# Schedule constants for writing the second group's sorted order table and building its neighbour lists inside the main tile loop

A Trainium2 kernel in raw Bass, reviewed for correctness before it was run.

## The reference

~~~python
import numpy as np
import jax
import jax.numpy as jnp
def _softmax(x, axis=-1):
    return jax.nn.softmax(x, axis=axis)
def _gelu(x):
    return jax.nn.gelu(x, approximate=True)
def _silu(x):
    return jax.nn.silu(x)
def _sigmoid(x):
    return jax.nn.sigmoid(x)
def _layernorm(x, axis=-1, eps=1e-05):
    m = jnp.mean(x, axis=axis, keepdims=True)
    v = jnp.var(x, axis=axis, keepdims=True)
    return (x - m) / jnp.sqrt(v + eps)
def _scatter_add(tgt, idx, src, axis=0):
    return tgt.at[idx].add(src)
def _segment_sum(src, seg, n):
    return jax.ops.segment_sum(src, seg, n)
kernel_name = 'mk_adj_resnorm_d1_adj_r2_83be5f'
def setup_inputs(seed: int=0):
    np.random.seed(seed)
    _w = jnp.asarray
    def _rec_inputs():
        import jax
        import jax.numpy as jnp
        _gk = jax.random.key(seed)
        x = -0.0005207 + 1.001 * jax.random.normal(jax.random.fold_in(_gk, 1), (4096, 256), jnp.float32)
        _a = jax.random.bernoulli(jax.random.fold_in(_gk, 2), 0.000488281, (4096, 4096))
        _af = _a.astype(jnp.float32)
        adj = _af
        return (x, adj)
    x, adj = _rec_inputs()
    def _L0_gnn_setup():
        import jax, jax.numpy as jnp
        import numpy as np
        N = 2048
        INPUT_DIM = 256
        KEY_DIM = 64
        OUT_DIM = 256
        N_HEADS = 8
        def _xavier_normal(key, shape, gain):
            fan_in, fan_out = (shape[-2], shape[-1])
            std = gain * (2.0 / (fan_in + fan_out)) ** 0.5
            return jax.random.normal(key, shape, dtype=jnp.float32) * std
        key = jax.random.key(seed)
        kx, ka, kk, kq, kv, ko = jax.random.split(key, 6)
        gain = 2.0 ** 0.5
        node_matrix = jax.random.normal(kx, (N, INPUT_DIM), dtype=jnp.float32)
        adjacency_matrix = jax.random.randint(ka, (N, N), 0, 2).astype(jnp.float32)
        Wks = _xavier_normal(kk, (N_HEADS, INPUT_DIM, KEY_DIM), gain)
        Wqs = _xavier_normal(kq, (N_HEADS, INPUT_DIM, KEY_DIM), gain)
        Wvs = _xavier_normal(kv, (N_HEADS, INPUT_DIM, KEY_DIM), gain)
        Wo = _xavier_normal(ko, (N_HEADS, KEY_DIM, OUT_DIM), gain)
        return {'node_matrix': node_matrix, 'adjacency_matrix': adjacency_matrix, 'Wks': Wks, 'Wqs': Wqs, 'Wvs': Wvs, 'Wo': Wo}
    _L0_gnn_all = _L0_gnn_setup()
    _L0_gnn_in = {k: v for k, v in _L0_gnn_all.items() if k in ('Wks', 'Wqs', 'Wvs', 'Wo')}
    del _L0_gnn_all
    return {'x': x, 'adj': adj, 'L0_gnn_Wks': _L0_gnn_in['Wks'], 'L0_gnn_Wqs': _L0_gnn_in['Wqs'], 'L0_gnn_Wvs': _L0_gnn_in['Wvs'], 'L0_gnn_Wo': _L0_gnn_in['Wo']}
def reference(x, adj, L0_gnn_Wks, L0_gnn_Wqs, L0_gnn_Wvs, L0_gnn_Wo):
    import jax
    import jax.numpy as jnp
    def _L0_gnn_ref(node_matrix, adjacency_matrix, Wks, Wqs, Wvs, Wo):
        import jax, jax.numpy as jnp
        import numpy as np
        N = 2048
        INPUT_DIM = 256
        KEY_DIM = 64
        OUT_DIM = 256
        N_HEADS = 8
        def _xavier_normal(key, shape, gain):
            fan_in, fan_out = (shape[-2], shape[-1])
            std = gain * (2.0 / (fan_in + fan_out)) ** 0.5
            return jax.random.normal(key, shape, dtype=jnp.float32) * std
        n = adjacency_matrix.shape[0]
        adj = jnp.maximum(adjacency_matrix, jnp.eye(n, dtype=adjacency_matrix.dtype))
        keys = jnp.einsum('nj,hjk->hnk', node_matrix, Wks)
        queries = jnp.einsum('nj,hjk->hnk', node_matrix, Wqs)
        values = jnp.einsum('nj,hjk->hnk', node_matrix, Wvs)
        key_dim = Wks.shape[-1]
        atts = jnp.einsum('hqk,hmk->hqm', queries, keys) / key_dim ** 0.5
        atts = atts - 1e+16 * (1.0 - adj)[None, :, :]
        atts = jax.nn.softmax(atts, axis=-1)
        return jnp.einsum('hqm,hmk,hko->qo', atts, values, Wo)
    x = _layernorm(x + _L0_gnn_ref(x, adj, L0_gnn_Wks, L0_gnn_Wqs, L0_gnn_Wvs, L0_gnn_Wo), axis=-1)
    return x
_drawn_inputs = setup_inputs
def setup_inputs(seed=0):
    import zlib
    import numpy as np
    out = dict(_drawn_inputs(seed))
    spreads = {}
    factors = {}
    for name, (base, spread) in spreads.items():
        noise = np.random.default_rng([zlib.crc32(name.encode()), seed]).standard_normal(out[name].shape)
        drawn = base * np.exp(spread * noise) if base else spread * noise
        out[name] = jnp.asarray(drawn.astype(out[name].dtype))
    for name, factor in factors.items():
        out[name] = (out[name] * factor).astype(out[name].dtype)
    return out
~~~

## The kernel before

This version passed the check below.

Parts that the change does not touch are left out, as marked.

~~~python
import numpy as np
import concourse.bass as bass
from concourse import mybir
from contextlib import ExitStack
def graph_attention_resnorm_kernel(nc, x, adj, wks, wqs, wvs, wo, out):
    fp32 = mybir.dt.float32
    bf16 = mybir.dt.bfloat16
    i32 = mybir.dt.int32
    u32 = mybir.dt.uint32
    ALU = mybir.AluOpType
    ACT = mybir.ActivationFunctionType
    AX = mybir.AxisListType
    P = 128
    N, D = x.shape
    H, _, KD = wks.shape
    HK = H * KD
    T = N // P
    DC = D // P
    HC = HK // P
    EPS = 1e-5
    BIG = 1e16
    SCALE = float(KD) ** -0.5
    BANK = 512
    NB = N // BANK
    DIGITS = N // BANK
    KEY = BANK
    SEGS = 4
    SEG = BANK // SEGS
    LEVELS = 3
    BIAS = 127 * KEY
    NEAR = 16
    CAND = LEVELS * SEGS * 8
    GT = 16
    G = T // GT
    CAPS = [12, 5, 5, 4, 4, 4, 3, 3, 3, 3, 2, 2, 2, 2, 2, 1]
    LIMITS = [(0, 1, 12), (1, 3, 5), (3, 6, 4), (6, 10, 3), (10, 15, 2), (15, 16, 1)]
    ORDER = [15, 12, 7, 13, 3, 10, 2, 9, 11, 0, 14, 5, 4, 8, 1, 6] + [GT + i for i in (2, 11, 12, 8, 4, 3, 10, 13, 1, 7, 5, 6, 14, 9, 15, 0)]
    CAP = [CAPS[i % GT] for i in ORDER]
    SLOTS = 25
    def rooms():
        user = [-1] * SLOTS
        plan = []
        for t, c in enumerate(CAP):
            a = min(range(SLOTS - c + 1), key=lambda a: (max(user[a:a + c]), a))
            plan.append((a, max(user[a:a + c]) + 1))
            user[a:a + c] = [t] * c
        return plan
    ROOM = rooms()
    PIECE = 6
    WEIGHED = 3
    TURNS, TILES, SCANS, BATCH = 4, 8, 6, 3
    EARLY = TURNS * SCANS + 1
    BATCHES = [(a, min(BATCH, T - a)) for a in range(0, T, BATCH)]
    STEPS = 4 + 4 * LEVELS + 1 + 3 * BATCH + 3
    NBAD = 2 * len(BATCHES) + G * len(LIMITS)
    RING = 8
    SIDES = 4
    RESULTS = 6
    X_AHEAD = 2
    LAG = 7
    LATE_FROM = 1
    SORT_AT = 9
    ORDER_AT = 10
    ORDER_PARTS = 2
    LISTS_AT = 12
    HALF = N // 2
    kv = nc.dram_tensor("kv_table", (N, 2 * HK), fp32, kind="Internal").ap()
    order = nc.dram_tensor("order_table", (N, 1 + NEAR), i32, kind="Internal").ap()
    ctx = ExitStack()
    with ctx:
        def sb(name, shape, dt=fp32):
            return ctx.enter_context(nc.sbuf_tensor(name, shape, dt))
        def sem(name):
            return ctx.enter_context(nc.semaphore(name))
        ident = sb("ident", [P, P])
        digit = sb("digit", [P, DIGITS, P], bf16)
        column = sb("column", [2, BANK], bf16)
        column_lo = sb("column_lo", [1, BANK], bf16)
        ones2 = sb("ones2", [2, P], bf16)
        ones = sb("ones", [P, P], bf16)
        before = sb("before", [P, P], bf16)
        ones_f = sb("ones_f", [P, NEAR * GT])
        degrees = sb("degrees", [P, NEAR, GT])
        nodes = sb("nodes", [P, T], i32)
        w = sb("w", [P, DC, 3 * HK])
        wo_sb = sb("wo_sb", [P, HC, D])
        eps = sb("eps", [P, 1])
        adj_sb = sb("adj_sb", [P, 2, 2, HALF])
        row = sb("row", [P, SIDES, 2 * HK + D])
        xT = sb("xT", [P, 2, DC, P])
        arena = sb("arena", [P, SLOTS, 2 * HK])
        keys = sb("keys", [P, BATCH, SEGS * 8], i32)
        col = sb("col", [P, BATCH, SEGS * 8], i32)
        bits = sb("bits", [P, BATCH, SEGS * 8], i32)
        val = sb("val", [P, LEVELS + 1, BATCH, SEGS * 8])
        expo = sb("expo", [P, BATCH, SEGS * 8], i32)
        power = sb("power", [P, BATCH, SEGS * 8], i32)
        cand = sb("cand", [P, BATCH, CAND])
        cand2 = sb("cand2", [P, BATCH, CAND])
        top = sb("top", [P, BATCH, NEAR])
        listed = sb("listed", [P, BATCH, NEAR])
        rec = sb("rec", [P, T, 1 + NEAR], i32)
        degree = sb("degree", [P, T])
        onehot = sb("onehot", [P, NEAR, GT], bf16)
        place = sb("place", [P, NEAR, GT])
        base = sb("base", [P, 1])
        rank = sb("rank", [P, T], i32)
        srt = sb("srt", [P, T, 1 + NEAR], i32)
        near = sb("near", [P, T, 1 + NEAR], i32)
        mask = sb("mask", [P, T, NEAR])
        crowd = sb("crowd", [P, 2 * len(BATCHES)])
        excess = sb("excess", [P, G * len(LIMITS)])
        bad = sb("bad", [P, NBAD])
        flag = sb("flag", [P, 1], i32)
        spent = row[:].rearrange("p b c -> p (b c)")
        prod = spent[:, 0:PIECE * HK].rearrange("p (a c) -> p a c", c=HK)
        xq = spent[:, PIECE * HK:PIECE * HK + RING * D].rearrange("p (u d) -> p u d", d=D)
        lg = sb("lg", [P, SIDES, CAPS[0], H])
        pr = sb("pr", [P, SIDES, CAPS[0], H])
        mx = sb("mx", [P, SIDES, H])
        sm = sb("sm", [P, SIDES, H])
        inv = sb("inv", [P, SIDES, H])
        o_sb = sb("o_sb", [P, HK])
        oT_sb = sb("oT_sb", [P, HC, P])
        joined_sb = sb("joined_sb", [P, RESULTS, D])
        st = sb("st", [P, SIDES, 6])
        mv4 = sb("mv4", [P, SIDES, 2])
        lnv = sb("lnv", [P, SIDES, 1])
        rs4 = sb("rs4", [P, SIDES, 1])
        less = sb("less", [P, SIDES, 1])
        shift = sb("shift", [P, SIDES, 1])
        logits = adj_sb[:, 0, :, :].rearrange("p h m -> p (h m)")
        kT = adj_sb[0:KD, 1, :, :].rearrange("p h m -> p (h m)")
        spare = arena[:].rearrange("p a c -> p (a c)")
        taken = [0]
        def carve(shape):
            n = int(np.prod(shape[1:]))
            v = spare[0:shape[0], taken[0]:taken[0] + n]
            taken[0] += n
            return v.rearrange("p (a c) -> p a c", c=shape[2]) if len(shape) == 3 else v
        vh = carve([P, T, KD])
        res = carve([P, T, D])
        woh = carve([KD, D])
        k_nat = carve([P, 4, KD])
        wqh = carve([P, DC, KD])
        x_nat = carve([P, D])
        x_natT = carve([P, DC, P])
        qT = carve([KD, P])
        pT = carve([P, 2, BANK])
        o_n = carve([P, KD])
        oT = carve([KD, P])
        nmax = sb("nmax", [P, 1])
        rsum = sb("rsum", [P, 1])
        rinv = sb("rinv", [P, 1])
        stats = sb("stats", [P, 6])
        mv = sb("mv", [P, 2])
        std = sb("std", [P, 1])
        rstd = sb("rstd", [P, 1])
        banks = [ctx.enter_context(nc.psum_tensor(f"bank{i}", [P, BANK], fp32)) for i in range(8)]
        PACK, XT, KV = 0, 2, 4
        XQ_PS, OT_PS, Q_PS, O_PS, Y_PS = 2, 3, 4, 6, 7
        w_in = sem("w_in")
        wq_in = sem("wq_in")
        column_ok = sem("column_ok")
        column_in = sem("column_in")
        adj_used = sem("adj_used")
        kv_copied = sem("kv_copied")
        order_out = sem("order_out")
        order_in = sem("order_in")
        wo_in = sem("wo_in")
        flag_ok = sem("flag_ok")
        sparse_done = sem("sparse_done")
        ident_zero = sem("ident_zero")
        ident_ok = sem("ident_ok")
        before_zero = sem("before_zero")
        sort_consts = sem("sort_consts")
        arena_zero = sem("arena_zero")
        rank_ok = sem("rank_ok")
        near_ok = sem("near_ok")
        joined = sem("joined")
        reusable = sem("reusable")
        pv_ps = sem("pv_ps")
        normed = sem("normed")
        digits_ok = sem("digits_ok")
        diag_ok = sem("diag_ok")
        keys_ok = sem("keys_ok")
        packed = sem("packed")
        xT_ps = sem("xT_ps")
        xT_ok = sem("xT_ok")
        kv_ps = sem("kv_ps")
        onehot_ok = sem("onehot_ok")
        place_ps = sem("place_ps")
        xqT_ps = sem("xqT_ps")
        shifted = sem("shifted")
        xqT_ok = sem("xqT_ok")
        q_ps = sem("q_ps")
        weighted = sem("weighted")
        o_copied = sem("o_copied")
        oT_ps = sem("oT_ps")
        oT_copied = sem("oT_copied")
        y_ps = sem("y_ps")
        bad_ok = sem("bad_ok")
        bad_ps = sem("bad_ps")
        eps_ok = sem("eps_ok")
        exps = sem("exps")
        moments = sem("moments")
        ln_ok = sem("ln_ok")
        rs_ok = sem("rs_ok")
        less_ok = sem("less_ok")
        shift_ok = sem("shift_ok")
        base_ok = sem("base_ok")
        decoded = sem("decoded")
        named = sem("named")
        placed = sem("placed")
        mask_ok = sem("mask_ok")
        excess_ok = sem("excess_ok")
        scores = sem("scores")
        products = sem("products")
        masked = sem("masked")
        maxima = sem("maxima")
        sums = sem("sums")
        inverses = sem("inverses")
        probs = sem("probs")
        half_moments = sem("half_moments")
        bad_part = sem("bad_part")
        x_in = [sem(f"x_in{i}") for i in range(4)]
        adj_in = [sem(f"adj_in{i}") for i in range(2)]
        rows_out = [sem(f"rows_out{i}") for i in range(4)]
        kv_in = [sem(f"kv_in{i}") for i in range(RING)]
        xq_in = [sem(f"xq_in{i}") for i in range(RING)]
        given = [sem(f"given{i}") for i in range(RESULTS)]
        passed_sp = sem("passed_sp")
        passed_pe = sem("passed_pe")
        passed_dve = sem("passed_dve")
        passed_pool = sem("passed_pool")
        g_xT_ok = sem("g_xT_ok")
        g_q_ps = sem("g_q_ps")
        g_res_in = sem("g_res_in")
        g_head_in = sem("g_head_in")
        g_k_in = sem("g_k_in")
        g_kT_ps = sem("g_kT_ps")
        g_kT_ok = sem("g_kT_ok")
        g_q_in = sem("g_q_in")
        g_adj_in = sem("g_adj_in")
        g_qT_ps = sem("g_qT_ps")
        g_qT_ok = sem("g_qT_ok")
        g_diag = sem("g_diag")
        g_bias = sem("g_bias")
        g_s_ps = sem("g_s_ps")
        g_logits = sem("g_logits")
        g_max = sem("g_max")
        g_exp = sem("g_exp")
        g_rinv = sem("g_rinv")
        g_pT_ps = sem("g_pT_ps")
        g_pT_ok = sem("g_pT_ok")
        g_pv = sem("g_pv")
        g_o = sem("g_o")
        g_oT_ps = sem("g_oT_ps")
        g_oT_ok = sem("g_oT_ok")
        g_head_done = sem("g_head_done")
        g_res = sem("g_res")
        g_stats = sem("g_stats")
        g_mv = sem("g_mv")
        g_std = sem("g_std")
        g_rstd = sem("g_rstd")
# ... lines 266 to 363 left out
        def _(pool):
# ... lines 365 to 411 left out
            for t in range(T + LAG):
                if t + X_AHEAD < T:
                    fetch_x(t + X_AHEAD)
                if t < T:
                    fetch(t)
                if 0 <= t - ORDER_AT < ORDER_PARTS:
                    write_order(1, t - ORDER_AT, ORDER_PARTS)
                if t >= LAG:
                    give(t - LAG)
# ... lines 421 to 699 left out
        def _(dve):
# ... lines 701 to 878 left out
            for v in range(T + 3):
                t = late_tile(v)
                done = late_tile(v - 1)
                if v < T:
                    score(v)
                if v == LISTS_AT:
                    lists(1)
                if t is not None:
# ... lines 887 to 953 left out
_INS = ['x', 'adj', 'L0_gnn_Wks', 'L0_gnn_Wqs', 'L0_gnn_Wvs', 'L0_gnn_Wo']
def kernel(**inputs):
# ... lines 956 to 961 left out
    for name in _INS:
        a = _np.ascontiguousarray(inputs[name])
        arrays[f"in_{name}_dram"] = a
        args.append(nc.dram_tensor(f"in_{name}_dram", a.shape, _mybir.dt.from_np(a.dtype), kind="ExternalInput").ap())
    shape = inputs['x'].shape
    args.append(nc.dram_tensor("out_0_dram", shape, _mybir.dt.float32, kind="ExternalOutput").ap())
# ... lines 968 to 971 left out
~~~

## The change

The second half of the nodes is sorted while the first half's tiles are being attended. Its scatter into `order_table` moves from two bursts on the Pool queue to four smaller ones, so that each loop trip delays the row gathers less. The vector engine's `lists(1)` moves from trip 12 to trip 14, so that it still follows the last piece of the write. The arithmetic and the amount of data stay the same.

~~~diff
--- before.py
+++ after.py
@@ -60,10 +60,10 @@
     LAG = 7
     LATE_FROM = 1
     SORT_AT = 9
     ORDER_AT = 10
-    ORDER_PARTS = 2
-    LISTS_AT = 12
+    ORDER_PARTS = 4
+    LISTS_AT = 14
     HALF = N // 2
     kv = nc.dram_tensor("kv_table", (N, 2 * HK), fp32, kind="Internal").ap()
     order = nc.dram_tensor("order_table", (N, 1 + NEAR), i32, kind="Internal").ap()
     ctx = ExitStack()
~~~

## The check

The check is the build for the chip, then a run in the instruction-level simulator with its race detector on. The run must end, and the outputs must be finite and agree with the reference within bounds. The ways it can end:

A. it passes
B. a data race: two accesses to the same memory (SBUF, PSUM or DRAM) that nothing orders, a PSUM bank conflict among them
C. a semaphore race: a wait that different increments can meet, or an increment or clear that is not ordered with a wait and can change what the wait sees
D. deadlock or hang: instructions wait on each other for ever, whether the build finds the cycle, the simulator stops, or the run times out
E. NaN or inf turns up in an output or on the way
F. wrong values: finite, but they differ from the reference by more than the check allows
G. a read of memory that was never written or still holds another tile's data, or an access out of bounds
H. the build refuses the kernel: no space, an operand or instruction that the hardware rules do not allow, or a check of the builder such as low-precision accumulation
I. the chip stops the program with an error

## The review, before the run

The sizes are T = 32, GT = 16 and G = 2. Tiles 0..15 use group 0's order and tiles 16..31 use group 1's. Only Pool's trips for `write_order(1, ...)` and the DVE trip for `lists(1)` move.

**Coverage of the write.** Parts 0..3 run at Pool trips 10..13 under `0 <= t - ORDER_AT < ORDER_PARTS`. Sixteen tiles divide by four, so nothing is dropped if the parts split the group's tiles. The part count is passed as an argument. If the scatter is one DMA per tile, `order_out` still reaches the same total. A total hard-coded per part would break, but the helper is parametric, so that is unlikely.

**Order table, DRAM.** Pool scatters `rec` to `order`, the table is loaded into `srt`, and `lists(1)` makes `near` and `mask`. The `order_out` and `order_in` semaphores carry this chain. The DMA page of the Trainium skill says that only the full completion count means the data has landed. The waits should therefore hold wherever the parts are issued, and the addresses do not move. No new race is visible.

**Does `lists(1)` wait for writes stuck behind DVE?** At v = 14 DVE runs `score(14)` first, which needs `fetch(14)`. Pool has passed trip 13 by then, so the fourth part is issued. This direction is safe.

**Arena slots.** Running `rooms()` by hand gives these results:
- Tile 9 takes slots 0..11 after tile 4.
- Tile 13 takes 22..24 after tile 8.
- Tile 14 takes 0..4 after tile 9, a threshold of 10.
- Tile 16 takes 8..12 after tile 10.

These waits concern tiles several trips behind DVE and do not depend on the two constants.

**First use of group 1 on Pool (least trusted).** Gathers of `x` run ahead: `if t + X_AHEAD < T: fetch_x(t + X_AHEAD)` with `X_AHEAD = 2`. Tile 16, the first of group 1, is therefore asked for at Pool trip 14, not 16. Within that trip `fetch_x(16)` stands before `fetch(14)`.

DVE's order at v = 14 is `score(14)`, then `if v == LISTS_AT: lists(1)`. If `fetch_x` takes its row numbers from `near` and waits on `near_ok`, the waits close a cycle:
- Pool trip 14: `fetch_x(16)` waits for `near_ok` from `lists(1)`, and `fetch(14)` is queued behind it.
- DVE trip 14: `score(14)` waits for the rows of `fetch(14)`, and `lists(1)` is queued behind it.

Neither can move. With `LISTS_AT = 12`, `score(12)` needs `fetch(12)`, which Pool issues before trip 14, so `lists(1)` did not have to wait for anything behind `fetch_x(16)`. A value of 13 would also be live, because `fetch(13)` precedes trip 14. Fourteen is the first value that fails.

The body of `fetch_x` is not shown. `near` is declared `[P, T, 1 + NEAR]`, with the extra leading column beside the neighbours, while `mask` has only `NEAR`. This suggests that the node number is taken from `near[:, t, 0]`, guarded by `near_ok`. If `fetch_x` instead reads `srt` after `order_in`, Pool waits only for the load of the table and the cycle is absent. In that case `near_ok` is first needed by `fetch(16)` at trip 16, which is safe.

**Other consumers.** `give(t - LAG)` reaches tile 16 at trip 23. `score(16)` comes two DVE trips after the lists. Neither reads group 1 early.

**Numerics, PSUM, shapes, build.** Operands, banks and dtypes are unchanged, so the softmax, layer norm and fallback path give the same results. No allocation changes size. If each wait is satisfied, the values are those of the version before.

The forecast rests on the guard in `fetch_x`. The look-ahead of two and the order of calls in both loops make trip 14 exactly one too late for a `near_ok` guard.

Chances: A 32%, B 3%, C 1%, D 60%, E 0.5%, F 1.5%, G 1%, H 0.5%, I 0.5%.

Forecast: D.

## The result

The version deadlocked.

~~~text
DeadlockException: Deadlock detected!
simulate(): machine quiescent with 41 timeline(s) still parked — deadlock:
  core 0 I-2269: parked on DeviceAcquire { device: Engine { engine: PE, component: WAIT_STAGE }, role: OTHER, parts: DeviceParts { mask: 65535, mode: 0 } }
  core 0 I-2269: parked on SemWait { wait: SyncWait { sync_type: semaphore, id: 182, ant_name: Some("xq_in0"), wait_mode: sem_ge_imm, wait_value: Some(48), wait_reg: None }, receive_overhead_ns: 29 }
  core 0 I-2270: parked on DeviceAcquire { device: Engine { engine: PE, component: WAIT_STAGE }, role: OTHER, parts: DeviceParts { mask: 65535, mode: 0 } }
  core 0 I-2272: parked on DeviceAcquire { device: Engine { engine: PE, component: WAIT_STAGE }, role: OTHER, parts: DeviceParts { mask: 65535, mode: 0 } }
  core 0 I-2274: parked on DeviceAcquire { device: Engine { engine: PE, component: WAIT_STAGE }, role: OTHER, parts: DeviceParts { mask: 65535, mode: 0 } }
  core 0 I-2275: parked on DeviceAcquire { device: Engine { engine: PE, component: WAIT_STAGE }, role: OTHER, parts: DeviceParts { mask: 65535, mode: 0 } }
  core 0 I-2276: parked on DeviceAcquire { device: Engine { engine: PE, component: WAIT_STAGE }, role: OTHER, parts: DeviceParts { mask: 65535, mode: 0 } }
  core 0 I-2277: parked on DeviceAcquire { device: Engine { engine: PE, component: WAIT_STAGE }, role: OTHER, parts: DeviceParts { mask: 65535, mode: 0 } }
  core 0 I-2279: parked on DeviceAcquire { device: Engine { engine: PE, component: WAIT_STAGE }, role: OTHER, parts: DeviceParts { mask: 65535, mode: 0 } }
  core 0 I-2281: parked on DeviceAcquire { device: Engine { engine: PE, component: ISSUE_QUEUE }, role: OTHER, parts: DeviceParts { mask: 65535, mode: 0 } }
  core 0 I-3450: parked on SemWait { wait: SyncWait { sync_type: semaphore, id: 131, ant_name: Some("xqT_ps"), wait_mode: sem_ge_imm, wait_value: Some(17), wait_reg: None }, receive_overhead_ns: 8 }
  core 0 I-3452: parked on DeviceAcquire { device: Engine { engine: Activation, component: WAIT_STAGE }, role: OTHER, parts: DeviceParts { mask: 65535, mode: 0 } }
  core 0 I-419: parked on SemWait { wait: SyncWait { sync_type: semaphore, id: 109, ant_name: Some("flag_ok"), wait_mode: sem_ge_imm, wait_value: Some(1), wait_reg: None }, receive_overhead_ns: 0 }
  core 0 I-5197: parked on SemWait { wait: SyncWait { sync_type: semaphore, id: 180, ant_name: Some("kv_in6"), wait_mode: sem_ge_imm, wait_value: Some(160), wait_reg: None }, receive_overhead_ns: 11 }
[cut]
~~~

## The repair

A later version passed the same check. Against the failing version:

~~~diff
--- before.py
+++ after.py
@@ -52,23 +52,23 @@
     EARLY = TURNS * SCANS + 1
     BATCHES = [(a, min(BATCH, T - a)) for a in range(0, T, BATCH)]
     STEPS = 4 + 4 * LEVELS + 1 + 3 * BATCH + 3
     NBAD = 2 * len(BATCHES) + G * len(LIMITS)
     RING = 8
     SIDES = 4
     RESULTS = 6
     X_AHEAD = 2
     LAG = 7
-    LATE_FROM = 1
-    SORT_AT = 9
-    ORDER_AT = 10
+    LATE_FROM = 0
+    SORT_AT = 8
+    ORDER_AT = 9
     ORDER_PARTS = 4
-    LISTS_AT = 14
+    LISTS_AT = 13
     HALF = N // 2
     kv = nc.dram_tensor("kv_table", (N, 2 * HK), fp32, kind="Internal").ap()
     order = nc.dram_tensor("order_table", (N, 1 + NEAR), i32, kind="Internal").ap()
     ctx = ExitStack()
     with ctx:
         def sb(name, shape, dt=fp32):
             return ctx.enter_context(nc.sbuf_tensor(name, shape, dt))
         def sem(name):
             return ctx.enter_context(nc.semaphore(name))
~~~

## Why

On the printed evidence the fault is `LISTS_AT = 14`, read against `X_AHEAD = 2` and the order of calls in two loops. It puts the making of group 1's lists one trip too late. The bodies of `fetch_x`, `fetch`, `score` and `lists` are left out, so the waits inside them are inferred.

**Code order.**
- Pool, trip 14: `fetch_x(t + X_AHEAD)` is `fetch_x(16)`. It stands before `fetch(t)`, which is `fetch(14)`.
- DVE, trip 14: `score(v)` is `score(14)`. It stands before `if v == LISTS_AT: lists(1)`.

Tile 16 is the first of group 1, because `GT = 16`. If `fetch_x(16)` takes its row numbers from the lists that `lists(1)` makes, Pool waits there for DVE. DVE waits in `score(14)` for the rows of `fetch(14)`, which Pool has not reached. The holder of each wait stands behind the other wait, so neither moves.

**The tool's numbers.** These counts assume 16 per gather and slot `t % RING`, with `RING = 8`.
- `xq_in0` at 48 is 3 × 16. Slot 0 serves tiles 0, 8 and 16, so PE lacks the `x` rows of tile 16.
- `xqT_ps` at 17 is the transpose of tile 16, at one increment per tile. It follows from PE's wait.
- `kv_in6` at 160 is 10 × 16. Slot 6 serves tiles 6 and 14. `ORDER[6]` is 2 and `ORDER[14]` is 1, so both have a `CAP` of 5. With one gather per neighbour slot, ten gathers end exactly with tile 14.

So tile 14's rows and tile 16's `x` are both missing, as the cycle requires. The wait on `flag_ok` names a flag not yet raised and adds nothing to the cause.

In the version before, `lists(1)` ran at DVE trip 12, behind `score(12)`. By the names that needs `fetch(12)`, which Pool issues before trip 14.

**The repair.** `LISTS_AT = 13` breaks the cycle. `score(13)` needs `fetch(13)`, which stands in Pool trip 13, ahead of `fetch_x(16)`. This cures the order; no wait is removed.

`ORDER_AT = 9` puts the four parts at Pool trips 9 to 12, so the lists still come one trip after the last part. By its name, `SORT_AT = 8` moves the sort one trip earlier. What `LATE_FROM = 0` shifts is not shown; the uses of both are left out.

`ORDER_PARTS = 4` stays and passes, so four parts are not the fault.

Changing only `LISTS_AT` to 13 looks live from the visible order: the last part would be issued in Pool trip 13, after `fetch(13)`. Not run.

**Not settled.** The printed text is cut and names no wait of Pool and no `near_ok`. The line for `kv_in6` does not name its engine. The missing DMAs alone would also fit a stall of Pool later in trip 13, at the last part or at `give(6)`. Nothing visible makes either of those depend on DVE trip 14. The semaphore that guards `fetch_x` is inferred.

## On a chip

If the inferred cycle is the real one, it would hang on a chip too, because each of two in-order streams would wait for an increment that is issued behind the other's wait, and no timing resolves that. This rests on the code order and on the Trainium skill's page "Debugging Trainium Hangs", which lists an unsatisfiable set of semaphore waits as a cause of kernel hangs. No run on a chip is shown.

## The review in hindsight

The review was right in letter and, as far as the printed evidence shows, in place. The deciding step was to shift the look-ahead into trip numbers: "Tile 16, the first of group 1, is therefore asked for at Pool trip 14, not 16." It then set the order of calls in each loop side by side and found `fetch_x(16)` ahead of `fetch(14)` on Pool, and `score(14)` ahead of `lists(1)` on DVE.

Its claim that a value of 13 would be live agrees with the repair, which also lowers `LATE_FROM`, `SORT_AT` and `ORDER_AT` by one.

It marked the guard in `fetch_x` as unseen and kept 32% for a pass on that account. That was fair, since the body is left out. Its hand run of `rooms()` was also sound: tile 14 takes slots 0..4 after tile 9, so the arena gives Pool no visible reason to wait for DVE trip 14.

## What to carry to other kernels

When a producer step is moved to another loop trip, find its earliest consumer with every look-ahead included. Here tile 16's `x` rows are fetched at trip 14, not 16. Then write out the calls of that trip on each engine in code order, and check that what the producer's engine needs first is issued before the consumer that waits. In a deadlock report, divide each wait value by the increment and map it to a tile through the ring slot; two tile numbers can be enough to name the trip.
